# A change to a kernel

A Trainium2 kernel in raw Bass. Each change is traced through the code before it is run; then its result is given, and at the end why.

## The kernel

This version passes the check below. Parts that the changes do not touch are left out, as marked.

~~~python
import concourse.bass as bass
from concourse import mybir
from contextlib import ExitStack
def early_fusion_kernel(nc: bass.Bass, patches, txt, convT, conv_bias, cls, pos, inT, dw_rows, dw_b, xpT, dtT, dt_b,
                        a_logs, d_skip, outT, router_w, router_b, w1, w2, w3, out):
    f32, bf16, u32, i32 = mybir.dt.float32, mybir.dt.bfloat16, mybir.dt.uint32, mybir.dt.int32
    ALU, ACT, AX = mybir.AluOpType, mybir.ActivationFunctionType, mybir.AxisListType
    B = patches.shape[0]
    KC = patches.shape[2]
    NPOS = patches.shape[3]
    NTXT = txt.shape[1]
    D = txt.shape[2]
    DH = D // 2
    L = NPOS + NTXT
    J = outT.shape[1]
    NS = a_logs.shape[2]
    RANK = (dtT.shape[0] - 64) if dtT.shape[0] > 64 else dtT.shape[0]
    E = router_w.shape[2]
    HID = w1.shape[3]
    HC = HID // 128
    T = B * L
    EPS = 1e-5
    ROWS = [(NPOS + 1) // 2, NPOS // 2, NTXT]
    OFF = [0, ROWS[0], NPOS]
    R0 = ROWS[0]
    NT = 3 * B
    NX = ((T + 127) // 128 * 128 - E) // 128 + E
    NH = NT // 2
    h0_d = nc.dram_tensor("h0", (B, R0, 3 * D), f32, kind="Internal").ap()
    xh_d = nc.dram_tensor("rows", (T + 128, 2 * D), f32, kind="Internal").ap()
    bc_d = nc.dram_tensor("bc_rows", (2, 4 * NS, L), f32, kind="Internal").ap()
    top = ExitStack()
    with top:
        def sem(name):
            return top.enter_context(nc.semaphore(name))
        def sb(stack, name, shape, dt=f32):
            return stack.enter_context(nc.sbuf_tensor(name, shape, dt))
        def ps(stack, name, shape):
            return stack.enter_context(nc.psum_tensor(name, shape, f32))
        ident = sb(top, "ident", [128, 128])
        zero_s = sb(top, "zero_s", [128, D])
        lg = sb(top, "lg", [128, NT, E])
        tri = sb(top, "tri", [128, 128])
        ones = sb(top, "ones", [128, 128])
        cols = sb(top, "cols", [128, 128])
        tok1 = sb(top, "tok1", [128, NT])
        dummy1 = sb(top, "dummy1", [128, 1])
        outside = sb(top, "outside", [128, 3])
        prio = sb(top, "prio", [128, E])
        start_f = sb(top, "start_f", [1, NX])
        rb_s = sb(top, "rb_s", [128, E])
        xh = [sb(top, f"xh{p}", [R0, 3, 2 * D]) for p in range(2)]
# ... lines 53 to 83 left out
        UN = 2 * NS
        LP = L + 1
        POOL_N = [n for n in range(NS - 2) if n % 3 == 1]
        NP = len(POOL_N)
        ND = NS - NP
        RING = 4
        RINGP = 2
        HALVES = [(0, 512), (512, J * L)]
        SLOTS = 8
        AHEAD = 4
# ... lines 94 to 116 left out
        s3 = ExitStack()
# ... lines 118 to 122 left out
        best = sb(s3, "best", [128, NT])
        prob = sb(s3, "prob", [128, NT])
        onehot = sb(s3, "onehot", [128, NT, E])
        place = sb(s3, "place", [128, NT, E])
        cnt = sb(s3, "cnt", [128, E, NT + 1])
        keep = sb(s3, "keep", [128, E, NT + 1])
        cum = sb(s3, "cum", [128, E, NT + 1])
# ... lines 130 to 134 left out
        row_f = sb(s3, "row_f", [128, NT])
        tile_f = sb(s3, "tile_f", [128, NT])
        texp = sb(s3, "texp", [1, NX])
        texp_i = sb(s3, "texp_i", [1, NX], i32)
        RQ = 8
        pick_row = [sb(s3, f"pick_row{n}", [128, 128]) for n in range(RQ)]
        pick_tile = [sb(s3, f"pick_tile{n}", [128, 2, NX]) for n in range(RQ)]
        empty = sb(s3, "empty", [128, NX])
        idx_f = sb(s3, "idx_f", [128, NX])
        idx_u = sb(s3, "idx_u", [128, NX], u32)
        prob_s = sb(s3, "prob_s", [128, NX])
        NXS = 6
        NOS = 3
        xs = [sb(s3, f"xs{n}", [128, 2 * D]) for n in range(NXS)]
        xsT = [sb(s3, f"xsT{p}", [DH, 2, 128]) for p in range(2)]
        g1 = [sb(s3, f"g1_{p}", [128, HID]) for p in range(2)]
        act_s = [sb(s3, f"act_s{p}", [128, HID]) for p in range(2)]
        actT = [sb(s3, f"actT{p}", [128, HC, 128]) for p in range(2)]
        ys = [sb(s3, f"ys{p}", [128, D], bf16) for p in range(2)]
        o_s = [sb(s3, f"o_s{n}", [128, D]) for n in range(NOS)]
# ... lines 155 to 161 left out
        rank_ps, cnt_ps, inv_ps = up_ps[:, 0, :, :], up_ps[:, 1, :, :], dn_ps
# ... lines 163 to 197 left out
        xh_out = [sem(f"xh_out{p}") for p in range(2)]
        consts = sem("consts")
        pad_out = sem("pad_out")
        ln2 = sem("ln2")
        wr_in = sem("wr_in")
        route = sem("route")
        mark_ok = sem("mark_ok")
        rexp = sem("rexp")
        rank_ok = sem("rank_ok")
        row_ok = sem("row_ok")
        tile_ok = sem("tile_ok")
        inv_ok = sem("inv_ok")
        idx_ok = sem("idx_ok")
        xs_in = [sem(f"xs_in{n}") for n in range(NXS)]
        xsT_ps = sem("xsT_ps")
# ... lines 213 to 223 left out
        W2_DMAS = 11
        W3_DMAS = 3
        SET2 = 14
        CONSTS = 12
        ROUTE_HOT = 7
        ROUTE_SLOT = 27
        block = top.enter_context(nc.Block())
        USES = [(1, "x", 0, 0), (2, "x", 1, 0), (3, "x", 2, 0), (7, "o", 0, 0), (7, "o", 1, 0), (9, "e", 0, 0),
                (10, "e", 1, 0), (12, "s", 0, 0), (13, "o", 2, 0), (15, "dt", 0, 0), (16, "bc", 0, 0),
# ... lines 233 to 235 left out
        def nth(kind, j):
            return [(u[1], u[2], u[3]) for u in USES].index((kind, j, 0))
        X_LAST, O_LAST, S_LAST, E_LAST = nth("x", 2), nth("o", 2), nth("s", 1), nth("e", 1)
        BC, Z_LAST, T_LAST = nth("bc", 0), nth("z", 2), nth("t", 1)
        AHEAD_OF = {"s": -2, "l": -2, "o": -1, "z": 0, "x": 1, "dt": 1, "bc": 1, "p": 1, "e": 2, "t": 2}
        SG_AT, SILU_AT, GATE_AT, DELTA0_AT, DELTA1_AT = (5, 6, 8, 10), 11, 0, 24, 0
        SOFT_AT = {20: (0, 0), 21: (0, 1), 30: (1, 0), 31: (1, 1)}
        LN_AT = {13: (0, 3), 14: (3, 4), 15: (4, 6), 16: (6, 7), 18: (7, 11), 24: (11, 13)}
        LN_OPS = 13
        LN2_AT = {14: (0, 1), 16: (1, 2), 22: (2, 3), 23: (3, 5), 26: (5, 6), 27: (6, 7), 29: (7, 8), 31: (8, 12)}
        LN2_OPS = 12
        def first_uses(b):
            return [u[1:] for u in USES if u[1] in ("e", "t")] if b is not None else []
        NO = 3
        FRONT = [u[1:] for u in USES if AHEAD_OF[u[1]] == 1]
        BEFORE = [(0, u) for u in first_uses(0)] + [(0, u) for u in FRONT] + [(1, u) for u in first_uses(1)]
        AFTER = [(B - 2, ("s", 0, 0)), (B - 2, ("s", 1, 0)), (B - 2, ("l", 0, 0)), (B - 1, ("o", 0, 0)), (B - 1, ("o", 1, 0)),
                 (B - 1, ("o", 2, 0)), (B - 1, ("s", 0, 0)), (B - 1, ("s", 1, 0)), (B - 1, ("l", 0, 0))]
        def active(i, kind):
            return 0 <= i + AHEAD_OF[kind] < B
        def number(i, n):
            if not isinstance(i, int):
                return number(2, 0) - 2 * len(USES) + len(USES) * i + n
            held = sum(active(b, u[1]) for b in range(i) for u in USES)
            return len(BEFORE) + held + sum(active(i, u[1]) for u in USES[:n] if i < B)
        def bank(i, n, par):
            return number(i if isinstance(i, int) else 4 + par, n) % 2
        def uses_at(i, unit):
            return [(n, kind, j, k) for n, (a, kind, j, k) in enumerate(USES)
                    if a == unit and (not isinstance(i, int) or active(i, kind))]
        def before_number(b, kind, j):
            return [(a, u[0], u[1]) for a, u in BEFORE].index((b, kind, j))
        def is_first(i):
            return isinstance(i, int) and i == 0
        def is_last(i):
            return isinstance(i, int) and i == B - 1
        def has(i, kind):
            return not isinstance(i, int) or active(i, kind)
        def on_pool(u):
            return u % NS in POOL_N
        def on_dve(u):
            return not on_pool(u)
        def dve_units(i, u):
            return 2 * ND * i + sum(1 for v in range(u) if not on_pool(v))
        def pool_units(i, u):
            return 2 * NP * i + sum(1 for v in range(u) if on_pool(v))
        def unit_at(i, u):
            return (i + u // UN, u % UN)
        def is_unit(i, u):
            i, u = unit_at(i, u)
            return not isinstance(i, int) or 0 <= i < B
        def all_batches(eng, body):
            body(0, 0, 0)
            body(1, 1, 0)
            with eng.Fori(1, (B - 4) // 2) as g:
                body(2 * g, 0, g)
                body(2 * g + 1, 1, g)
            for i in range(B - 4, B):
                body(i, i % 2, i // 2)
        @block.sync
        def _(sp):
            def load_xt(b):
                sp.dma_start(xt[:, :, :], patches[b]).then_inc(xt_in, 16)
            def load_txt(b):
                sp.dma_start(h0[0:NTXT, 2, :], txt[b]).then_inc(txt_in, 16)
            sp.dma_start(convT_s[:, :, :], convT).then_inc(w1_in, 16)
            load_xt(0)
            sp.dma_start(posb[:, 0, :], pos[0:R0]).then_inc(w1_in, 16)
            sp.dma_start(posb[0:ROWS[1], 1, :], pos[R0:NPOS]).then_inc(w1_in, 16)
            sp.dma_start(emb_bias[1:R0, 0, :], conv_bias[0:R0 - 1]).then_inc(w1_in, 16)
            sp.dma_start(emb_bias[0:1, 0, :], cls).then_inc(w1_in, 16)
            sp.dma_start(emb_bias[0:ROWS[1], 1, :], conv_bias[0:ROWS[1]]).then_inc(w1_in, 16)
            sp.wait_ge(clear1, 2)
            load_txt(0)
# ... lines 310 to 314 left out
            def store_h0(b):
                sp.wait_ge(ln1, LN_OPS * b + 2)
                sp.dma_start(h0_d[b], h0[:, :, :].rearrange("r t d -> r (t d)")).then_inc(h0_out, 16)
            def next_txt(b):
                sp.wait_ge(ln1, LN_OPS * b)
                load_txt(b)
            def fill_pads():
                sp.wait_ge(consts, 1)
                for a in range(2):
                    sp.dma_start(xh_d[T:T + 128, D * a:D * a + D], zero_s[:, :]).then_inc(pad_out, 16)
                sp.dma_start(rb_s[:, :], router_b).then_inc(wr_in, 16)
            def load_res(i, p):
                sp.dma_start(xh[p][:, :, D:2 * D], h0_d[i].rearrange("r (t d) -> r t d", t=3)).then_inc(hres_in[p], 16)
            def store_xh(b, p):
                sp.wait_ge(ln2, LN2_OPS * b + LN2_OPS)
                for t in range(3):
                    sp.dma_start(xh_d[bass.ds(L * b + OFF[t], ROWS[t]), :], xh[p][0:ROWS[t], t, :]).then_inc(xh_out[p], 16)
            def store_bc(b, p, count):
                sp.wait_ge(misc_free, count)
                sp.dma_start(bc_d[p], bc_sb[:, :]).then_inc(bc_out, 16)
            def load_bc(i, k, p):
                j, n = (i, 0) if k == 1 else (i - 1, NS)
                if not is_first(i):
                    sp.wait_ge(dbu_ok, UN * j + n)
                if k == 0:
                    sp.wait_ge(bc_out, 16 * i + 16)
                sp.dma_start(b_all[k][:, :, :], bc_d[p, 2 * NS * k:2 * NS * k + NS].unsqueeze(0)
                             .to_broadcast([128, NS, L])).then_inc(b_in[k], 16)
                if not is_first(i):
                    sp.wait_ge(hc_free, dve_units(j, n) + 1)
                sp.dma_start(c_all[k][:, :, :], bc_d[p, 2 * NS * k + NS:2 * NS * k + 2 * NS].unsqueeze(0)
                             .to_broadcast([128, NS, L])).then_inc(c_in[k], 16)
            def body(i, p, g):
                load_bc(i, 1, p)
                if has(i, "s"):
                    store_xh(i - 2, p)
                    sp.wait_ge(xh_out[p], 48 * g)
                sp.wait_ge(h0_out, 16 * i + 16)
                load_res(i, p)
# ... lines 354 to 381 left out
            sp.wait_ge(scan_ok, UN * B)
            sp.dma_start(w3_s, w3).then_inc(w3_in, 16)
            store_xh(B - 1, 1)
        @block.gpsimd
        def _(gp):
            gp.memset(zero_s[:, :], 0.0).then_inc(consts, 1)
            gp.memset(ident[:, :], 0.0).then_inc(gp_set, 1)
            gp.memset(ones[:, :], 1.0).then_inc(gp_set, 1)
            gp.memset(outside[:, :], 0.0).then_inc(gp_set, 1)
            gp.wait_ge(gp_set, 3)
            gp.affine_select(out=ident[:, :], in_=ident[:, :], compare_op=ALU.not_equal, fill=1.0, base=0,
                             pattern=[[-1, 128]], channel_multiplier=1).then_inc(gp_set, 1)
            gp.affine_select(out=tri[:, :], in_=ones[:, :], compare_op=ALU.is_gt, fill=0.0, base=0,
                             pattern=[[1, 128]], channel_multiplier=-1).then_inc(consts, 1)
            for t in range(3):
                gp.affine_select(out=outside[:, t:t + 1], in_=outside[:, t:t + 1], compare_op=ALU.is_gt, fill=1000.0,
                                 base=ROWS[t], pattern=[[0, 1]], channel_multiplier=-1).then_inc(consts, 1)
                gp.iota(tok1[:, t:NT:3], pattern=[[L, B]], base=OFF[t] + 1, channel_multiplier=1,
                        allow_small_or_imprecise_dtypes=True).then_inc(consts, 1)
            gp.iota(start_f[:, :], pattern=[[128, NX]], base=0, channel_multiplier=0,
                    allow_small_or_imprecise_dtypes=True).then_inc(consts, 1)
            gp.iota(prio[:, :], pattern=[[-1, E]], base=E, channel_multiplier=0,
                    allow_small_or_imprecise_dtypes=True).then_inc(consts, 1)
            gp.iota(cols[:, :], pattern=[[1, 128]], base=0, channel_multiplier=0,
                    allow_small_or_imprecise_dtypes=True).then_inc(consts, 1)
            gp.iota(dummy1[:, :], pattern=[[1, 1]], base=T + 1, channel_multiplier=1,
                    allow_small_or_imprecise_dtypes=True).then_inc(consts, 1)
            gp.wait_ge(set2, SET2)
            gp.memset(dbu_s[:, :, :, 0:1], 0.0).then_inc(pads, 1)
            def delta_du(i, k):
                gp.wait_ge(sp_ln, 2 * i + k + 1)
                if not is_first(i):
                    gp.wait_ge(da_ok, UN * (i - 1) + NS * k + NS)
                gp.tensor_tensor(delta[:, k, :, :], relx[:, :, :], absx[:, :, :], ALU.add).then_inc(delta_ok, 1)
                gp.wait_ge(delta_ok, 2 * i + k + 1)
                gp.wait_ge(u_ok, i + 1)
                if not is_first(i):
                    gp.wait_ge(dbu_ok, UN * (i - 1) + NS * k + NS)
                gp.tensor_tensor(du[:, k, :, :], delta[:, k, :, :], u_s[:, :, :], ALU.mult).then_inc(du_ok, 1)
            def times_sigmoid(i):
                gp.wait_ge(sg_ok, i + 1)
                if not is_first(i):
                    gp.wait_ge(skip_ok, i)
                    gp.wait_ge(du_ok, 2 * i)
                gp.tensor_tensor(u_s[:, :, :], relx[:, :, :], absx[:, :, :], ALU.mult).then_inc(u_ok, 1)
            def times_b(i, u):
                k, n = u // NS, u % NS
# ... lines 429 to 443 left out
            def times_c(i, u):
                k, n = u // NS, u % NS
                if n == POOL_N[0]:
                    gp.wait_ge(c_in[k], 16 * i + 16)
                gp.wait_ge(scan_ok, UN * i + u + 1)
                m = pool_units(0, u)
                if not (is_first(i) and m < RINGP):
                    gp.wait_ge(hp_free, pool_units(i, u) - RINGP + 1)
                gp.tensor_tensor(hp[:, m % RINGP, :].rearrange("p (j t) -> p j t", j=J), dbu_s[:, u % SLOTS, :, 1:LP],
                                 c_all[k][:, n:n + 1, :].to_broadcast([128, J, L]), ALU.mult).then_inc(hp_full, 1)
            def body(i, p, g):
                for u in range(UN):
                    if u == DELTA1_AT:
                        delta_du(i, 1)
                    if u == SILU_AT and not is_last(i):
                        times_sigmoid(i + 1)
                    if u == DELTA0_AT and not is_last(i):
                        delta_du(i + 1, 0)
                    if u % 2 == 0 and is_unit(i, u + AHEAD):
                        times_b(*unit_at(i, u + AHEAD))
                    if u and on_pool(u - 1):
                        times_c(i, u - 1)
# ... lines 466 to 475 left out
            gp.memset(keep[:, :, 0:1], 0.0).then_inc(mark_ok, 1)
            gp.wait_ge(consts, CONSTS - 1)
            gp.wait_ge(route, ROUTE_SLOT)
            for c in range(NT):
                if c >= RQ:
                    gp.wait_ge(inv_ok, c - RQ + 1)
                gp.tensor_scalar(pick_row[c % RQ][:, :], cols[:, :], row_f[:, c:c + 1], None, ALU.is_equal)\
                  .then_inc(row_ok, 1)
            def gather(t):
                if t >= NXS:
                    gp.wait_ge(o_ok, t - NXS + 1)
                gp.indirect_dma_start(xs[t % NXS][:, :], None, xh_d,
                                      bass.IndirectOffsetOnAxis(ap=idx_u[:, t:t + 1], axis=0)).then_inc(xs_in[t % NXS], 16)
            def scatter(t):
                gp.wait_ge(o_ok, t + 1)
                if t > 0:
                    gp.wait_ge(o_out[(t - 1) % NOS], 16 * ((t - 1) // NOS) + 16)
                gp.indirect_dma_start(out, bass.IndirectOffsetOnAxis(ap=idx_u[:, t:t + 1], axis=0),
                                      o_s[t % NOS][:, :], None).then_inc(o_out[t % NOS], 16)
            gp.wait_ge(idx_ok, 3)
            for p in range(2):
                gp.wait_ge(xh_out[p], 48 * (B // 2))
            gp.wait_ge(pad_out, 32)
            for t in range(3):
                gather(t)
            for t in range(NX + 2):
# ... lines 502 to 505 left out
            for n in range(NOS):
                gp.wait_ge(o_out[n], 16 * len(range(n, NX, NOS)))
        @block.scalar
        def _(act):
            act.preload_act_table_set("natural_log_exp_and_others")
            act.wait_ge(clear1, 6)
            def take(count, bk, kind, j, k, b, p):
                act.wait_ge(misc_full, count + 1)
                m = misc[:, bk, :]
                if kind == "x":
                    if j == 0 and not is_first(b):
                        act.wait_ge(delta_ok, 2 * b)
                    act.activation(relx[:, j, :], m[:, 0:L], ACT.Identity, bias=dwb[:, j:j + 1]).then_inc(misc_free, 1)
                elif kind == "o":
                    act.activation(xh[p][0:ROWS[j], j, D:2 * D], m[0:ROWS[j], 0:D], ACT.Copy,
                                   accum_out=lst2[0:ROWS[j], 0, j:j + 1]).then_inc(misc_free, 1)
                elif kind == "s":
                    act.activation(x2T[:, j, :], m[0:DH, 0:L], ACT.Copy).then_inc(misc_free, 1)
# ... lines 524 to 585 left out
            def norm2(b, p, a, z, o_last):
                c = LN2_OPS * b
                mean, rstd, shift = lst2[:, 1, :], lst2[:, 4, :], lst2[:, 5, :]
                for op in range(a, z):
                    if op == 0:
                        act.wait_ge(misc_free, o_last + 1)
                        act.activation(mean, lst2[:, 0, :], ACT.Copy, scale=-1.0 / D).then_inc(ln2, 1)
                    elif op < 4:
                        t = op - 1
                        act.wait_ge(ln2, c + 1)
                        act.activation(junk[0:ROWS[t], t, :], xh[p][0:ROWS[t], t, D:2 * D], ACT.Square,
                                       bias=mean[0:ROWS[t], t:t + 1], accum_out=lst2[0:ROWS[t], 2, t:t + 1]).then_inc(ln2, 1)
                    elif op == 4:
                        act.wait_ge(ln2, c + 4)
                        act.activation(lst2[:, 3, :], lst2[:, 2, :], ACT.Ln, scale=1.0 / D, bias=c_eps[:, :]).then_inc(ln2, 1)
                    elif op == 5:
                        act.wait_ge(ln2, c + 5)
                        act.activation(rstd, lst2[:, 3, :], ACT.Exp, scale=-0.5).then_inc(ln2, 1)
                    elif op < 9:
                        t = op - 6
                        act.wait_ge(ln2, c + 6)
                        act.activation(shift[:, t:t + 1], mean[:, t:t + 1], ACT.Copy, scale=rstd[:, t:t + 1]).then_inc(ln2, 1)
                    else:
                        t = op - 9
                        act.wait_ge(ln2, c + 9)
                        act.activation(xh[p][0:ROWS[t], t, 0:D], xh[p][0:ROWS[t], t, D:2 * D], ACT.Identity,
                                       scale=rstd[0:ROWS[t], t:t + 1], bias=shift[0:ROWS[t], t:t + 1]).then_inc(ln2, 1)
            def soft(nxt, k, step):
                c = 4 * (2 * nxt + k)
                if step == 0:
                    act.wait_ge(sp_exp, c + 3)
                    act.activation(absx[:, :, :], absx[:, :, :], ACT.Exp, scale=-1.0).then_inc(sp_exp, 1)
                else:
                    act.wait_ge(sp_exp, c + 4)
                    act.activation(absx[:, :, :], absx[:, :, :], ACT.Ln, bias=1.0).then_inc(sp_ln, 1)
# ... lines 621 to 680 left out
            for n, (b, (kind, j, k)) in enumerate(AFTER):
                c = number(B, 0) + n
                take(c, c % 2, kind, j, k, b, b % 2)
                if kind == "o" and j == 2:
                    norm2(b, b % 2, 0, LN2_OPS, c)
            act.wait_ge(route, 4)
            act.activation(lt[:, :, :], lt[:, :, :], ACT.Exp).then_inc(rexp, 1)
            def xsT_copy(t):
                act.wait_ge(xsT_ps, t + 1)
                if t >= 2:
                    act.wait_ge(up_ok, t - 1)
                act.activation(xsT[t % 2][:, :, :], tr3[0:DH, t % 2, 0:256].rearrange("p (a b) -> p a b", a=2),
                               ACT.Copy).then_inc(xsT_ok, 1)
# ... lines 694 to 710 left out
        def _(pe):
# ... lines 712 to 777 left out
            def sums_after(u):
                return [v for v in (u - 1, u - 3) if 0 <= v < UN and on_pool(v) == (v == u - 3)]
            LATE = [v for u in range(UN, UN + 3) for v in sums_after(u)]
# ... lines 781 to 793 left out
            def skip(i):
                if not is_first(i):
                    pe.wait_ge(gated, i)
                for j in range(J):
                    for n, (a, b) in enumerate(HALVES):
                        a, b = max(a, L * j), min(b, L * j + L)
                        if a < b:
                            mm = pe.matmul(y_ps[:, a:b], diag_d[:, j, :], u_s[:, j, a - L * j:b - L * j],
                                           start=(j == 0 or a == 512), stop=False)
                mm.then_inc(skip_ok, 1)
# ... lines 804 to 825 left out
            for n, (b, (kind, j, k)) in enumerate(AFTER):
                c = number(B, 0) + n
                put(c, c % 2, kind, j, k, b, b % 2, b // 2, 0, c)
            pe.wait_ge(route, ROUTE_HOT)
            pe.wait_ge(misc_free, number(B, 0) + len(AFTER))
            for ops, out_ps in ((tri, rank_ps), (ones, cnt_ps)):
                for n in range(2):
                    mm = pe.matmul(out_ps[:, n, 0:NH * E], ops[:, :],
                                   onehot[:, NH * n:NH * n + NH, :].rearrange("p t e -> p (t e)"), start=True, stop=True)
                mm.then_inc(rank_ok, 1)
            for c in range(NT):
                pe.wait_ge(row_ok, c + 1)
                pe.wait_ge(tile_ok, c + 1)
                pe.matmul(inv_ps[:, 0:2 * NX], pick_row[c % RQ][:, :],
                          pick_tile[c % RQ][:, :, :].rearrange("p a t -> p (a t)"),
                          start=(c == 0), stop=(c == NT - 1)).then_inc(inv_ok, 1)
            def expert_of(t):
                return pe.value_load(texp_i[0:1, t:t + 1], min_val=0, max_val=E - 1)
            def transpose_x(t):
                pe.wait_ge(xs_in[t % NXS], 16 * (t // NXS) + 16)
                if t >= 2:
                    pe.wait_ge(xsT_ok, t - 1)
                for h in range(2):
                    mm = pe.transpose(tr3[0:DH, t % 2, 128 * h:128 * h + 128], xs[t % NXS][:, DH * h:DH * h + DH],
                                      ident[:, :])
                mm.then_inc(xsT_ps, 1)
            pe.wait_ge(w3_in, 16 * W3_DMAS)
            pe.wait_ge(idx_ok, 4)
# ... lines 854 to 888 left out
        def _(dve):
# ... lines 890 to 914 left out
            def gate(i, p):
                dve.wait_ge(hc_free, dve_units(i, UN))
                dve.wait_ge(hp_free, pool_units(i, UN))
                dve.wait_ge(misc_free, number(i, Z_LAST) + 1)
                dve.tensor_tensor(yg[:, :, :], y_ps[:, 0:J * L].rearrange("p (j t) -> p j t", j=J), z_s[:, :, :], ALU.mult).then_inc(gated, 1)
            def scan(i, u):
                k = u // NS
                dve.wait_ge(dbu_ok, UN * i + u + 1)
                dve.wait_ge(da_ok, UN * i + u + 1)
                a = da_ps[:, u % 2, 0:J * LP]
                b = dbu_s[:, u % SLOTS, :, :].rearrange("p j t -> p (j t)")
                o = b if on_pool(u) else a
                if k == 1:
                    a, b, o = a[:, ::-1], b[:, ::-1], o[:, ::-1]
                dve.tensor_tensor_scan(o, a, b, 0.0, ALU.mult, ALU.add).then_inc(scan_ok, 1)
            def times_c(i, u, p):
                k, n = u // NS, u % NS
                if n == 0:
                    dve.wait_ge(c_in[k], 16 * i + 16)
                m = dve_units(0, u)
                if not (is_first(i) and m < RING):
                    dve.wait_ge(hc_free, dve_units(i, u) - RING + 1)
                dve.wait_ge(scan_ok, UN * i + u + 1)
                h = da_ps[:, u % 2, 0:J * LP].rearrange("p (j t) -> p j t", j=J)[:, :, 1:LP]
                dve.tensor_tensor(hc[:, (m + 2 * ND * p) % RING, :].rearrange("p (j t) -> p j t", j=J), h, c_all[k][:, n:n + 1, :].to_broadcast([128, J, L]), ALU.mult)\
                   .then_inc(hc_full, 1)
            def body(i, p, g):
                for u in range(UN):
                    scan(i, u)
                    if not on_pool(u):
                        times_c(i, u, p)
                    if u == GATE_AT and not is_first(i):
                        gate(i - 1, 1 - p)
# ... lines 948 to 951 left out
            def step(ins):
                ins.then_inc(route, 1)
                done[0] += 1
                dve.wait_ge(route, done[0])
            def over_e(x):
                return x.unsqueeze(2).to_broadcast([128, NT, E])
            dve.wait_ge(misc_free, number(B, 0) + len(AFTER))
            dve.wait_ge(wr_in, 16)
            dve.wait_ge(consts, CONSTS)
            step(dve.tensor_tensor(lg[:, :, :], lg[:, :, :], rb_s[:, :].unsqueeze(1).to_broadcast([128, NT, E]), ALU.add))
            step(dve.tensor_reduce(lmax[:, :], lg[:, :, :], AX.X, ALU.max))
# ... lines 963 to 965 left out
            step(dve.tensor_reduce(best[:, :], onehot[:, :, :], AX.X, ALU.max))
            step(dve.tensor_tensor(best[:, :].rearrange("p (b t) -> p b t", t=3), best[:, :].rearrange("p (b t) -> p b t", t=3),
                                   outside[:, :].unsqueeze(1).to_broadcast([128, B, 3]), ALU.add))
            step(dve.tensor_tensor(onehot[:, :, :], onehot[:, :, :], over_e(best[:, :]), ALU.is_equal))
            assert done[0] == ROUTE_HOT
            dve.wait_ge(rexp, 1)
            step(dve.tensor_reduce(lmax[:, :], lt[:, :, :], AX.X, ALU.add))
            step(dve.reciprocal(prob[:, :], lmax[:, :]))
            dve.wait_ge(mark_ok, 3)
            dve.wait_ge(rank_ok, 2)
            for n in range(2):
                step(dve.tensor_copy(cnt[:, :, 1 + NH * n:1 + NH * n + NH],
# ... lines 978 to 986 left out
                step(dve.tensor_tensor(place[:, NH * n:NH * n + NH, :], rank_ps[:, n, 0:NH * E].rearrange("p (t e) -> p t e", e=E),
                                       cum[:, :, NH * n:NH * n + NH].rearrange("p e t -> p t e"), ALU.add))
            step(dve.tensor_tensor(place[:, :, :], place[:, :, :], ends[:, 0:E].unsqueeze(1).to_broadcast([128, NT, E]), ALU.add))
            step(dve.tensor_tensor(place[:, :, :], place[:, :, :], onehot[:, :, :], ALU.mult))
            step(dve.tensor_reduce(slot_f[:, :], place[:, :, :], AX.X, ALU.add))
            step(dve.tensor_copy(slot_i[:, 0, :], slot_f[:, :]))
            step(dve.tensor_scalar(slot_i[:, 1, :], slot_i[:, 0, :], 127, None, ALU.bitwise_and))
            step(dve.tensor_scalar(slot_i[:, 2, :], slot_i[:, 0, :], 7, None, ALU.logical_shift_right))
            step(dve.tensor_copy(tile_f[:, :], slot_i[:, 2, :]))
            step(dve.tensor_tensor(row_f[:, :].rearrange("p (b t) -> p b t", t=3), slot_i[:, 1, :].rearrange("p (b t) -> p b t", t=3),
                                   outside[:, :].unsqueeze(1).to_broadcast([128, B, 3]), ALU.add))
            assert done[0] == ROUTE_SLOT, (done[0], ROUTE_SLOT)
            for c in range(NT):
                if c >= RQ:
                    dve.wait_ge(inv_ok, c - RQ + 1)
                dve.tensor_scalar(pick_tile[c % RQ][:, 0, :], cols[:, 0:NX], tile_f[:, c:c + 1], tok1[:, c:c + 1],
                                  ALU.is_equal, ALU.mult)
                dve.tensor_scalar(pick_tile[c % RQ][:, 1, :], cols[:, 0:NX], tile_f[:, c:c + 1], prob[:, c:c + 1],
                                  ALU.is_equal, ALU.mult).then_inc(tile_ok, 1)
            step(dve.memset(texp[:, :], 0.0))
            for e in range(1, E):
                step(dve.scalar_tensor_tensor(texp[:, :], start_f[:, :], ends[0:1, e:e + 1], texp[:, :],
                                              ALU.is_ge, ALU.add))
            dve.wait_ge(inv_ok, NT)
            step(dve.tensor_scalar(empty[:, :], inv_ps[:, 0:NX], 0.0, dummy1[:, :], ALU.is_equal, ALU.mult))
            step(dve.scalar_tensor_tensor(idx_f[:, :], inv_ps[:, 0:NX], -1.0, empty[:, :], ALU.add, ALU.add))
            dve.tensor_copy(idx_u[:, :], idx_f[:, :]).then_inc(idx_ok, 3)
            dve.tensor_copy(prob_s[:, :], inv_ps[:, NX:2 * NX]).then_inc(route, 1)
            dve.tensor_copy(texp_i[:, :], texp[:, :]).then_inc(idx_ok, 1)
            for t in range(NX + 2):
                if t < NX:
                    dve.wait_ge(g1_ok, t + 1)
                    if t >= 2:
                        dve.wait_ge(actT_ps, t - 1)
                    dve.tensor_tensor(act_s[t % 2][:, :], g1[t % 2][:, :], up_ps[:, t % 2, 1, :], ALU.mult).then_inc(act_ok, 1)
                if t >= 2:
                    v = t - 2
                    dve.wait_ge(dn_ok, v + 1)
                    dve.tensor_copy(ys[v % 2][:, :], dn_ps[:, 0:D]).then_inc(ys_ok, 1)
                    dve.wait_ge(ys_ok, v + 1)
                    if v == 0:
                        dve.wait_ge(route, done[0] + 1)
                    if v >= NOS:
                        dve.wait_ge(o_out[v % NOS], 16 * (v // NOS))
                    dve.wait_ge(xs_in[v % NXS], 16 * (v // NXS) + 16)
                    dve.scalar_tensor_tensor(o_s[v % NOS][:, :], ys[v % 2][:, :], prob_s[:, v:v + 1],
                                             xs[v % NXS][:, D:2 * D], ALU.mult, ALU.add).then_inc(o_ok, 1)
_INS = ["patches", "txt", "convT", "conv_bias", "cls", "pos", "inT", "dw_rows", "dw_b", "xpT", "dtT", "dt_b", "a_logs",
        "d_skip", "outT", "router_w", "router_b", "w1", "w2", "w3"]
def kernel(x, txt, L0_tok_conv_w, L0_tok_conv_b, L0_tok_cls_token, L0_tok_pos_emb, L0_attn_in_proj_w, L0_attn_conv_w,
# ... lines 1037 to 1041 left out
    B, C, H, W = x.shape
    D, _, P, _ = L0_tok_conv_w.shape
    n = H // P
    DH, J = D // 2, L0_attn_out_proj_w.shape[1] // 128
    R = L0_attn_dt_proj_w.shape[2]
    S = L0_attn_A_logs.shape[1]
    E, _, HID = L0_ffn_w1.shape
# ... lines 1049 to 1053 left out
    rows = [xw[k, R:] for k in range(2)] + [xw[0, :R], np.zeros((64 - R, xw.shape[2]), f), xw[1, :R]]
# ... lines 1055 to 1057 left out
    def by_block(a, *rest):
        return np.asarray(a).reshape(-1, 128, *rest).transpose(1, 0, *range(2, 2 + len(rest)))
# ... lines 1060 to 1083 left out
    for name in _INS:
        a = np.ascontiguousarray(arrays[name])
        feeds[f"in_{name}"] = a
        args.append(nc.dram_tensor(f"in_{name}", a.shape, mybir.dt.from_np(a.dtype), kind="ExternalInput").ap())
    L = n * n + 1 + txt.shape[1]
    out = nc.dram_tensor("out", (B * L + 128, D), mybir.dt.float32, kind="ExternalOutput").ap()
# ... lines 1090 to 1093 left out
~~~

## The check

Each version is built for the chip and then run in the instruction-level simulator with its race detector on. The run must end, and the outputs must be finite and agree with the reference within bounds. A version can fail by a data race, a semaphore race, a deadlock, NaN or inf, wrong values, a read of memory that it has not written, or a refusal by the build. The simulator fills memory that was never written with NaN and refuses most reads of bytes that still belong to an earlier tile.

## Change 1, to the kernel above

~~~diff
--- before.py
+++ after.py
@@ -27,7 +27,8 @@
     NX = ((T + 127) // 128 * 128 - E) // 128 + E
     NH = NT // 2
     h0_d = nc.dram_tensor("h0", (B, R0, 3 * D), f32, kind="Internal").ap()
-    xh_d = nc.dram_tensor("rows", (T + 128, 2 * D), f32, kind="Internal").ap()
+    W = 2 * D + 1
+    xh_d = nc.dram_tensor("rows", (T + 128, W), f32, kind="Internal").ap()
     bc_d = nc.dram_tensor("bc_rows", (2, 4 * NS, L), f32, kind="Internal").ap()
     top = ExitStack()
     with top:
@@ -40,10 +41,11 @@
         ident = sb(top, "ident", [128, 128])
         zero_s = sb(top, "zero_s", [128, D])
         lg = sb(top, "lg", [128, NT, E])
-        tri = sb(top, "tri", [128, 128])
+        tri = sb(top, "tri", [128, 128], bf16)
         ones = sb(top, "ones", [128, 128])
         cols = sb(top, "cols", [128, 128])
-        tok1 = sb(top, "tok1", [128, NT])
+        ones_b = sb(top, "ones_b", [128, 128], bf16)
+        tok = sb(top, "tok", [128, NT, 2])
         dummy1 = sb(top, "dummy1", [128, 1])
         outside = sb(top, "outside", [128, 3])
         prio = sb(top, "prio", [128, E])
@@ -123,6 +125,7 @@
         best = sb(s3, "best", [128, NT])
         prob = sb(s3, "prob", [128, NT])
         onehot = sb(s3, "onehot", [128, NT, E])
+        chosen = sb(s3, "chosen", [128, NT, E], bf16)
         place = sb(s3, "place", [128, NT, E])
         cnt = sb(s3, "cnt", [128, E, NT + 1])
         keep = sb(s3, "keep", [128, E, NT + 1])
@@ -136,16 +139,18 @@
         tile_f = sb(s3, "tile_f", [128, NT])
         texp = sb(s3, "texp", [1, NX])
         texp_i = sb(s3, "texp_i", [1, NX], i32)
-        RQ = 8
-        pick_row = [sb(s3, f"pick_row{n}", [128, 128]) for n in range(RQ)]
-        pick_tile = [sb(s3, f"pick_tile{n}", [128, 2, NX]) for n in range(RQ)]
+        GT = 8
+        NG = NT // GT
+        is_tile = [sb(s3, f"is_tile{n}", [128, GT, NX], bf16) for n in range(2)]
+        row_d = [sb(s3, f"row_d{n}", [128, GT, 128]) for n in range(2)]
+        pick_row = [sb(s3, f"pick_row{n}", [128, GT, 128], bf16) for n in range(2)]
+        pick_tile = [sb(s3, f"pick_tile{n}", [128, GT, 2, NX], bf16) for n in range(2)]
         empty = sb(s3, "empty", [128, NX])
         idx_f = sb(s3, "idx_f", [128, NX])
         idx_u = sb(s3, "idx_u", [128, NX], u32)
-        prob_s = sb(s3, "prob_s", [128, NX])
         NXS = 6
         NOS = 3
-        xs = [sb(s3, f"xs{n}", [128, 2 * D]) for n in range(NXS)]
+        xs = [sb(s3, f"xs{n}", [128, W]) for n in range(NXS)]
         xsT = [sb(s3, f"xsT{p}", [DH, 2, 128]) for p in range(2)]
         g1 = [sb(s3, f"g1_{p}", [128, HID]) for p in range(2)]
         act_s = [sb(s3, f"act_s{p}", [128, HID]) for p in range(2)]
@@ -206,6 +211,9 @@
         rank_ok = sem("rank_ok")
         row_ok = sem("row_ok")
         tile_ok = sem("tile_ok")
+        same_ok = sem("same_ok")
+        dist_ok = sem("dist_ok")
+        prob_out = sem("prob_out")
         inv_ok = sem("inv_ok")
         idx_ok = sem("idx_ok")
         xs_in = [sem(f"xs_in{n}") for n in range(NXS)]
@@ -224,8 +232,9 @@
         W2_DMAS = 11
         W3_DMAS = 3
         SET2 = 14
-        CONSTS = 12
+        CONSTS = 16
         ROUTE_HOT = 7
+        ROUTE_PROB = 9
         ROUTE_SLOT = 27
         block = top.enter_context(nc.Block())
         USES = [(1, "x", 0, 0), (2, "x", 1, 0), (3, "x", 2, 0), (7, "o", 0, 0), (7, "o", 1, 0), (9, "e", 0, 0),
@@ -320,15 +329,15 @@
                 load_txt(b)
             def fill_pads():
                 sp.wait_ge(consts, 1)
-                for a in range(2):
-                    sp.dma_start(xh_d[T:T + 128, D * a:D * a + D], zero_s[:, :]).then_inc(pad_out, 16)
+                for a, w in ((0, D), (D, D), (2 * D, W - 2 * D)):
+                    sp.dma_start(xh_d[T:T + 128, a:a + w], zero_s[:, 0:w]).then_inc(pad_out, 16)
                 sp.dma_start(rb_s[:, :], router_b).then_inc(wr_in, 16)
             def load_res(i, p):
                 sp.dma_start(xh[p][:, :, D:2 * D], h0_d[i].rearrange("r (t d) -> r t d", t=3)).then_inc(hres_in[p], 16)
             def store_xh(b, p):
                 sp.wait_ge(ln2, LN2_OPS * b + LN2_OPS)
                 for t in range(3):
-                    sp.dma_start(xh_d[bass.ds(L * b + OFF[t], ROWS[t]), :], xh[p][0:ROWS[t], t, :]).then_inc(xh_out[p], 16)
+                    sp.dma_start(xh_d[bass.ds(L * b + OFF[t], ROWS[t]), 0:2 * D], xh[p][0:ROWS[t], t, :]).then_inc(xh_out[p], 16)
             def store_bc(b, p, count):
                 sp.wait_ge(misc_free, count)
                 sp.dma_start(bc_d[p], bc_sb[:, :]).then_inc(bc_out, 16)
@@ -382,6 +391,10 @@
             sp.wait_ge(scan_ok, UN * B)
             sp.dma_start(w3_s, w3).then_inc(w3_in, 16)
             store_xh(B - 1, 1)
+            sp.wait_ge(route, ROUTE_PROB)
+            for t in range(3):
+                sp.dma_start(xh_d[0:T, 2 * D:2 * D + 1].rearrange("(b l) o -> l b o", l=L)[OFF[t]:OFF[t] + ROWS[t], :, :],
+                             prob[0:ROWS[t], t:NT:3].unsqueeze(2), allow_slow_non_contiguous=True).then_inc(prob_out, 16)
         @block.gpsimd
         def _(gp):
             gp.memset(zero_s[:, :], 0.0).then_inc(consts, 1)
@@ -391,12 +404,16 @@
             gp.wait_ge(gp_set, 3)
             gp.affine_select(out=ident[:, :], in_=ident[:, :], compare_op=ALU.not_equal, fill=1.0, base=0,
                              pattern=[[-1, 128]], channel_multiplier=1).then_inc(gp_set, 1)
-            gp.affine_select(out=tri[:, :], in_=ones[:, :], compare_op=ALU.is_gt, fill=0.0, base=0,
+            gp.tensor_copy(ones_b[:, :], ones[:, :]).then_inc(consts, 1)
+            gp.wait_ge(consts, 2)
+            gp.affine_select(out=tri[:, :], in_=ones_b[:, :], compare_op=ALU.is_gt, fill=0.0, base=0,
                              pattern=[[1, 128]], channel_multiplier=-1).then_inc(consts, 1)
             for t in range(3):
                 gp.affine_select(out=outside[:, t:t + 1], in_=outside[:, t:t + 1], compare_op=ALU.is_gt, fill=1000.0,
                                  base=ROWS[t], pattern=[[0, 1]], channel_multiplier=-1).then_inc(consts, 1)
-                gp.iota(tok1[:, t:NT:3], pattern=[[L, B]], base=OFF[t] + 1, channel_multiplier=1,
+                gp.iota(tok[:, t:NT:3, 0], pattern=[[1, B]], base=1, channel_multiplier=0,
+                        allow_small_or_imprecise_dtypes=True).then_inc(consts, 1)
+                gp.iota(tok[:, t:NT:3, 1], pattern=[[0, B]], base=OFF[t] - L // 2, channel_multiplier=1,
                         allow_small_or_imprecise_dtypes=True).then_inc(consts, 1)
             gp.iota(start_f[:, :], pattern=[[128, NX]], base=0, channel_multiplier=0,
                     allow_small_or_imprecise_dtypes=True).then_inc(consts, 1)
@@ -404,7 +421,7 @@
                     allow_small_or_imprecise_dtypes=True).then_inc(consts, 1)
             gp.iota(cols[:, :], pattern=[[1, 128]], base=0, channel_multiplier=0,
                     allow_small_or_imprecise_dtypes=True).then_inc(consts, 1)
-            gp.iota(dummy1[:, :], pattern=[[1, 1]], base=T + 1, channel_multiplier=1,
+            gp.iota(dummy1[:, :], pattern=[[1, 1]], base=T + L - L // 2, channel_multiplier=1,
                     allow_small_or_imprecise_dtypes=True).then_inc(consts, 1)
             gp.wait_ge(set2, SET2)
             gp.memset(dbu_s[:, :, :, 0:1], 0.0).then_inc(pads, 1)
@@ -476,11 +493,12 @@
             gp.memset(keep[:, :, 0:1], 0.0).then_inc(mark_ok, 1)
             gp.wait_ge(consts, CONSTS - 1)
             gp.wait_ge(route, ROUTE_SLOT)
-            for c in range(NT):
-                if c >= RQ:
-                    gp.wait_ge(inv_ok, c - RQ + 1)
-                gp.tensor_scalar(pick_row[c % RQ][:, :], cols[:, :], row_f[:, c:c + 1], None, ALU.is_equal)\
-                  .then_inc(row_ok, 1)
+            for g in range(NG):
+                c = GT * g
+                if g >= 2:
+                    gp.wait_ge(row_ok, 2 * g - 2)
+                gp.tensor_tensor(row_d[g % 2][:, :, :], cols[:, :].unsqueeze(1).to_broadcast([128, GT, 128]),
+                                 row_f[:, c:c + GT].unsqueeze(2).to_broadcast([128, GT, 128]), ALU.subtract).then_inc(dist_ok, 1)
             def gather(t):
                 if t >= NXS:
                     gp.wait_ge(o_ok, t - NXS + 1)
@@ -495,7 +513,8 @@
             gp.wait_ge(idx_ok, 3)
             for p in range(2):
                 gp.wait_ge(xh_out[p], 48 * (B // 2))
-            gp.wait_ge(pad_out, 32)
+            gp.wait_ge(pad_out, 48)
+            gp.wait_ge(prob_out, 48)
             for t in range(3):
                 gather(t)
             for t in range(NX + 2):
@@ -685,6 +704,13 @@
                     norm2(b, b % 2, 0, LN2_OPS, c)
             act.wait_ge(route, 4)
             act.activation(lt[:, :, :], lt[:, :, :], ACT.Exp).then_inc(rexp, 1)
+            for g in range(NG):
+                act.wait_ge(dist_ok, g + 1)
+                act.activation(row_d[g % 2][:, :, :], row_d[g % 2][:, :, :], ACT.Abs).then_inc(row_ok, 1)
+                act.wait_ge(row_ok, 2 * g + 1)
+                if g >= 2:
+                    act.wait_ge(inv_ok, g - 1)
+                act.activation(pick_row[g % 2][:, :, :], row_d[g % 2][:, :, :], ACT.Relu, scale=-1.0, bias=1.0).then_inc(row_ok, 1)
             def xsT_copy(t):
                 act.wait_ge(xsT_ps, t + 1)
                 if t >= 2:
@@ -828,17 +854,19 @@
                 put(c, c % 2, kind, j, k, b, b % 2, b // 2, 0, c)
             pe.wait_ge(route, ROUTE_HOT)
             pe.wait_ge(misc_free, number(B, 0) + len(AFTER))
-            for ops, out_ps in ((tri, rank_ps), (ones, cnt_ps)):
+            for ops, out_ps in ((tri, rank_ps), (ones_b, cnt_ps)):
                 for n in range(2):
                     mm = pe.matmul(out_ps[:, n, 0:NH * E], ops[:, :],
-                                   onehot[:, NH * n:NH * n + NH, :].rearrange("p t e -> p (t e)"), start=True, stop=True)
+                                   chosen[:, NH * n:NH * n + NH, :].rearrange("p t e -> p (t e)"), start=True, stop=True)
                 mm.then_inc(rank_ok, 1)
-            for c in range(NT):
-                pe.wait_ge(row_ok, c + 1)
-                pe.wait_ge(tile_ok, c + 1)
-                pe.matmul(inv_ps[:, 0:2 * NX], pick_row[c % RQ][:, :],
-                          pick_tile[c % RQ][:, :, :].rearrange("p a t -> p (a t)"),
-                          start=(c == 0), stop=(c == NT - 1)).then_inc(inv_ok, 1)
+            for g in range(NG):
+                pe.wait_ge(row_ok, 2 * g + 2)
+                pe.wait_ge(tile_ok, g + 1)
+                for c in range(GT):
+                    mm = pe.matmul(inv_ps[:, 0:2 * NX], pick_row[g % 2][:, c, :],
+                                   pick_tile[g % 2][:, c, :, :].rearrange("p a t -> p (a t)"),
+                                   start=(g == 0 and c == 0), stop=(g == NG - 1 and c == GT - 1))
+                mm.then_inc(inv_ok, 1)
             def expert_of(t):
                 return pe.value_load(texp_i[0:1, t:t + 1], min_val=0, max_val=E - 1)
             def transpose_x(t):
@@ -966,11 +994,12 @@
             step(dve.tensor_reduce(best[:, :], onehot[:, :, :], AX.X, ALU.max))
             step(dve.tensor_tensor(best[:, :].rearrange("p (b t) -> p b t", t=3), best[:, :].rearrange("p (b t) -> p b t", t=3),
                                    outside[:, :].unsqueeze(1).to_broadcast([128, B, 3]), ALU.add))
-            step(dve.tensor_tensor(onehot[:, :, :], onehot[:, :, :], over_e(best[:, :]), ALU.is_equal))
+            step(dve.tensor_tensor(chosen[:, :, :], onehot[:, :, :], over_e(best[:, :]), ALU.is_equal))
             assert done[0] == ROUTE_HOT
             dve.wait_ge(rexp, 1)
             step(dve.tensor_reduce(lmax[:, :], lt[:, :, :], AX.X, ALU.add))
             step(dve.reciprocal(prob[:, :], lmax[:, :]))
+            assert done[0] == ROUTE_PROB
             dve.wait_ge(mark_ok, 3)
             dve.wait_ge(rank_ok, 2)
             for n in range(2):
@@ -987,7 +1016,7 @@
                 step(dve.tensor_tensor(place[:, NH * n:NH * n + NH, :], rank_ps[:, n, 0:NH * E].rearrange("p (t e) -> p t e", e=E),
                                        cum[:, :, NH * n:NH * n + NH].rearrange("p e t -> p t e"), ALU.add))
             step(dve.tensor_tensor(place[:, :, :], place[:, :, :], ends[:, 0:E].unsqueeze(1).to_broadcast([128, NT, E]), ALU.add))
-            step(dve.tensor_tensor(place[:, :, :], place[:, :, :], onehot[:, :, :], ALU.mult))
+            step(dve.tensor_tensor(place[:, :, :], place[:, :, :], chosen[:, :, :], ALU.mult))
             step(dve.tensor_reduce(slot_f[:, :], place[:, :, :], AX.X, ALU.add))
             step(dve.tensor_copy(slot_i[:, 0, :], slot_f[:, :]))
             step(dve.tensor_scalar(slot_i[:, 1, :], slot_i[:, 0, :], 127, None, ALU.bitwise_and))
@@ -996,22 +1025,24 @@
             step(dve.tensor_tensor(row_f[:, :].rearrange("p (b t) -> p b t", t=3), slot_i[:, 1, :].rearrange("p (b t) -> p b t", t=3),
                                    outside[:, :].unsqueeze(1).to_broadcast([128, B, 3]), ALU.add))
             assert done[0] == ROUTE_SLOT, (done[0], ROUTE_SLOT)
-            for c in range(NT):
-                if c >= RQ:
-                    dve.wait_ge(inv_ok, c - RQ + 1)
-                dve.tensor_scalar(pick_tile[c % RQ][:, 0, :], cols[:, 0:NX], tile_f[:, c:c + 1], tok1[:, c:c + 1],
-                                  ALU.is_equal, ALU.mult)
-                dve.tensor_scalar(pick_tile[c % RQ][:, 1, :], cols[:, 0:NX], tile_f[:, c:c + 1], prob[:, c:c + 1],
-                                  ALU.is_equal, ALU.mult).then_inc(tile_ok, 1)
+            for g in range(NG):
+                c = GT * g
+                if g >= 2:
+                    dve.wait_ge(inv_ok, g - 1)
+                dve.tensor_tensor(is_tile[g % 2][:, :, :], cols[:, 0:NX].unsqueeze(1).to_broadcast([128, GT, NX]),
+                                  tile_f[:, c:c + GT].unsqueeze(2).to_broadcast([128, GT, NX]), ALU.is_equal).then_inc(same_ok, 1)
+                dve.wait_ge(same_ok, g + 1)
+                dve.tensor_tensor(pick_tile[g % 2][:, :, :, :], is_tile[g % 2][:, :, :].unsqueeze(2).to_broadcast([128, GT, 2, NX]),
+                                  tok[:, c:c + GT, :].unsqueeze(3).to_broadcast([128, GT, 2, NX]), ALU.mult).then_inc(tile_ok, 1)
             step(dve.memset(texp[:, :], 0.0))
             for e in range(1, E):
                 step(dve.scalar_tensor_tensor(texp[:, :], start_f[:, :], ends[0:1, e:e + 1], texp[:, :],
                                               ALU.is_ge, ALU.add))
-            dve.wait_ge(inv_ok, NT)
+            dve.wait_ge(inv_ok, NG)
             step(dve.tensor_scalar(empty[:, :], inv_ps[:, 0:NX], 0.0, dummy1[:, :], ALU.is_equal, ALU.mult))
-            step(dve.scalar_tensor_tensor(idx_f[:, :], inv_ps[:, 0:NX], -1.0, empty[:, :], ALU.add, ALU.add))
+            step(dve.scalar_tensor_tensor(empty[:, :], empty[:, :], float(L // 2 - L), inv_ps[:, NX:2 * NX], ALU.add, ALU.add))
+            step(dve.scalar_tensor_tensor(idx_f[:, :], inv_ps[:, 0:NX], float(L), empty[:, :], ALU.mult, ALU.add))
             dve.tensor_copy(idx_u[:, :], idx_f[:, :]).then_inc(idx_ok, 3)
-            dve.tensor_copy(prob_s[:, :], inv_ps[:, NX:2 * NX]).then_inc(route, 1)
             dve.tensor_copy(texp_i[:, :], texp[:, :]).then_inc(idx_ok, 1)
             for t in range(NX + 2):
                 if t < NX:
@@ -1024,12 +1055,10 @@
                     dve.wait_ge(dn_ok, v + 1)
                     dve.tensor_copy(ys[v % 2][:, :], dn_ps[:, 0:D]).then_inc(ys_ok, 1)
                     dve.wait_ge(ys_ok, v + 1)
-                    if v == 0:
-                        dve.wait_ge(route, done[0] + 1)
                     if v >= NOS:
                         dve.wait_ge(o_out[v % NOS], 16 * (v // NOS))
                     dve.wait_ge(xs_in[v % NXS], 16 * (v // NXS) + 16)
-                    dve.scalar_tensor_tensor(o_s[v % NOS][:, :], ys[v % 2][:, :], prob_s[:, v:v + 1],
+                    dve.scalar_tensor_tensor(o_s[v % NOS][:, :], ys[v % 2][:, :], xs[v % NXS][:, 2 * D:2 * D + 1],
                                              xs[v % NXS][:, D:2 * D], ALU.mult, ALU.add).then_inc(o_ok, 1)
 _INS = ["patches", "txt", "convT", "conv_bias", "cls", "pos", "inT", "dw_rows", "dw_b", "xpT", "dtT", "dt_b", "a_logs",
         "d_skip", "outT", "router_w", "router_b", "w1", "w2", "w3"]
~~~

### Trace

1. The hunks in order.
- `xh_d` grows from 2*D to W = 2*D+1 columns.
- `tri` becomes bf16, `ones_b` (bf16) is new, and `tok` [128, NT, 2] replaces `tok1`.
- `chosen` (bf16) is new.
- Rings of 8 `pick_row`/`pick_tile` become 2 slots of GT=8 chunks, with `is_tile` and `row_d` added. `prob_s` goes, and `xs` widens to W.
- Semaphores `same_ok`, `dist_ok`, `prob_out` are new. CONSTS becomes 16 and ROUTE_PROB is 9.
- `fill_pads` issues three pad DMAs, `store_xh` writes columns 0:2*D, and SP stores `prob` into column 2*D.
- Pool gets new constants, a `row_d` loop, and waits `pad_out` 48 and `prob_out` 48.
- ScalarE gets an Abs/Relu loop on `row_d`.
- TensorE uses `ones_b`, `chosen`, and grouped inverse matmuls.
- VectorE gets `chosen`, grouped pick_tile, new index arithmetic, and the scale read from `xs`.

2. Does `consts` still add up? The increments are zero_s 1, ones_b 2, tri 3, then three trips of outside, tok 0 and tok 1 (3*3 = 9) giving 12, start_f 13, prio 14, cols 15, dummy1 16. CONSTS = 16 agrees. Pool's `gp.wait_ge(consts, CONSTS - 1)` is 15, which is met at cols, the operand it reads. `gp.wait_ge(consts, 2)` before `tri` can only be met by zero_s and ones_b together, because tri has not been issued. `ones_b` itself reads `ones` after `gp_set` 3. `fill_pads` waits for 1: the ones_b copy stands behind `gp.wait_ge(gp_set, 3)`, but zero_s is not in `gp_set`. Could ones_b's increment arrive before zero_s completes? Each Pool core works its own share in queue order, and an instruction completes when all eight are done, so zero_s completes first.

3. Who orders TensorE's reads of `tri` and `ones_b`? PE waits `route` 7, and VectorE's first step stands behind `dve.wait_ge(consts, CONSTS)`. All constants precede it. `chosen` is the seventh step, and `assert done[0] == ROUTE_HOT` confirms that. Both matmul operands are bf16. The values are 0 and 1 and the sums are fp32 in PSUM, so ranks and counts are exact.

4. Does anything still need the old `onehot`? The printed readers after the mark are the two matmuls and the `place` multiply, both switched to `chosen`. Lines 978 to 986 are left out and are not guessed at.

5. `row_d` handshake. g=0: Pool writes slot 0, dist_ok 1. ScalarE waits 1, Abs gives row_ok 1, waits 1, Relu gives row_ok 2. g=1 uses slot 1, ending at row_ok 4. g=2: Pool waits `row_ok` 2*2-2 = 2, the Relu of g=0, the last reader of slot 0. g=5: Pool waits 8, the Relu of g=3, same slot 1. At the last g the wait is 2*NG-2-2, the Relu of NG-3. Only ScalarE increments `row_ok`, and it waits between Abs and Relu, so each value has one meaning.

6. `pick_row` and `pick_tile` reuse. At g=2 ScalarE and VectorE wait `inv_ok` 1, which follows the eighth matmul of group 0. Matmuls complete in program order, so one increment covers all eight. At g=5 the wait is 4, groups 0 to 3. PE waits `row_ok` 2g+2 (Relu of g done) and `tile_ok` g+1. `is_tile` at g=2 overwrites bytes read by VectorE's g=0 product; `inv_ok` 1 implies `tile_ok` 1, so that read is over. The product waits `same_ok` g+1. No cycle: PE group g needs only production g, which needs only PE group g-2.

7. Do groups cover every chunk? NG = NT // GT with NT = 3*B, so B must be a multiple of 8. The value of B is not printed. `all_batches` and NH show that it is even and at least 4, not that it is a multiple of 8. The last flag `g == NG - 1` would be well formed even with a remainder, so a bad B would silently lose tokens. This stays a small open risk.

8. Is the one-hot right? Relu(1 - |cols - row|) is 1 at distance 0 and 0 at any integer distance of 1 or more. Rows outside a chunk carry +1000 in `row_f`, so |d| is at least 873 and the result is 0. Abs is a filler function present in every table set by the Trainium skill's ScalarE LUT page, so it adds no missing-table hazard beside Exp and Ln.

9. bf16 exactness of the token. tok 0 = b+1, exact up to 256. tok 1 = OFF[t]+p-L//2. For valid rows this lies between -(L//2) and L-1-L//2, below 256 in magnitude since L is at most 3*128 = 384. Each slot gets one contribution, so PSUM holds the exact value.

10. Index arithmetic. Filled slot: `empty` = 0 + (L//2 - L) + (off - L//2) = off - L, and idx = L*(b+1) + off - L = L*b + off. Empty slot: T + L - L//2 + p + L//2 - L + 0 = T + p, times-L term 0. That lies in [T, T+127], inside both xh_d and out. Each instruction has one PSUM input. `inv_ps` reads end before `idx_ok` 4, which PE waits for before further work, so removing `prob_s` opens nothing.

11. The prob column. SP waits `route` 9; steps 8 and 9 are the reduction and the reciprocal, asserted by `ROUTE_PROB`. Column 2*D is stored for l in [OFF[t], OFF[t]+ROWS[t]) and all b; the three ranges tile 0..L-1. Source is [ROWS, B, 1] and destination [ROWS, B, 1], same order. `store_xh` may still be in flight but touches columns 0:2*D only. Pad rows get column 2*D from `zero_s[:, 0:1]`. Gather waits `xh_out`, `pad_out` 48 (3*16) and `prob_out` 48, each a full total. So every byte of a gathered row is written and landed.

12. Would the build refuse the one-column DMAs? The prob stores carry `allow_slow_non_contiguous=True`; the pad store with w=1 does not. Its last dim is one element at step 1 on both sides, and its row pitch is the leading dim, as for any column slice. No printed line shows a rule that refuses it, but this is the builder behaviour least settled here.

13. Could SP's new wait hang? It is issued after w3 and the last `store_xh`. Route 9 needs rexp and misc_free, neither of which needs SP's later work. The gather is downstream of it. No cycle.

14. Removed waits. `dve.wait_ge(route, done[0] + 1)` guarded `prob_s`. The scalar is now `xs[...][:, 2*D:2*D+1]`, read after the `xs_in` wait, and the slot is refilled only after `o_ok`. It is fp32 on the same partitions as in1.

15. Operands. The widest tensor_tensor has three free dims, [GT, 2, NX], which fits a three-dim layout. Pool's subtract is SBUF only. Space: `row_d` adds 2*8*128*4 = 8192 bytes; pick_row stays 4096; `is_tile`, `chosen` and `tok` add a few KiB. The total cannot be formed. `keep` and neighbours shift by `chosen`'s size; the Pool memsets' earlier waits are partly left out.

16. Forecast. No fault was found in the printed lines. The remaining risks are the unflagged pad-column DMA, the divisibility of NT by 8, and the SBUF total. The riskiest new access is the gather of column 2*D, closed by `gp.wait_ge(prob_out, 48)`. The version is expected to pass.

Verdict before the run: it passes the check (chance of passing: 80 in 100).

### Result

The version was refused by the build.

~~~text
ValueError: Your last dimension for rows ap.ap=[[385, 128]] isn't contiguous! This results in O(n) DMAs for 1 element each. Fix or silence with `dma_start(..., allow_slow_non_contiguous=True)` or `with nc.allow_non_contiguous_dma(reason=...)`, which add [1, 1] padding
  line 1119, in kernel: early_fusion_kernel(nc, *args, out)
  line 304, in early_fusion_kernel: @block.sync
  line 380, in _: fill_pads()
  line 333, in fill_pads: sp.dma_start(xh_d[T:T + 128, a:a + w], zero_s[:, 0:w]).then_inc(pad_out, 16)
~~~

## Trying a fix

Step 12 named this risk: line 333's third trip, `(2 * D, W - 2 * D)`, stores one column without the flag. `[[385, 128]]` is W's pitch over 128 pad rows, its one-element dimension gone. Resplitting columns D to W keeps every run contiguous, `zero_s` unchanged and the total 48.

~~~diff
--- before.py
+++ after.py
@@ -330,5 +330,5 @@
             def fill_pads():
                 sp.wait_ge(consts, 1)
-                for a, w in ((0, D), (D, D), (2 * D, W - 2 * D)):
+                for a, w in ((0, D), (D, DH), (D + DH, W - D - DH)):
                     sp.dma_start(xh_d[T:T + 128, a:a + w], zero_s[:, 0:w]).then_inc(pad_out, 16)
                 sp.dma_start(rb_s[:, :], router_b).then_inc(wr_in, 16)
~~~

With W = 385, D is 192 and DH 96, so the widths are 192, 96 and 97. They cover every column once, and each fits in `zero_s`. Three DMAs still give `pad_out` 48. The prob stores are one-element runs by nature and already carry their flag. The refusal may have hidden a left-out reader of `onehot`, or NT not divisible by 8; a pass remains likely. Chance of passing: 82 in 100.

The patched version passed the check.

The run confirms that the resplit is accepted and that the results stay within bounds in the simulator; the patched version was not run on a chip. It cures the fault for the check: no pad store is one column wide any more, the same bytes are filled, and `pad_out` still reaches 48. No overlap and no part of the change is given up. The `prob` stores remain one-element runs under their flag.

## Why change 1 failed

The rule comes from the message: in raw Bass, a DMA pattern whose last remaining dimension is not contiguous, here the row pitch of 385, counts as one transfer per element, and the builder refuses it unless the call opts in. Before the change both pad stores were D columns wide, so a contiguous last dimension always remained. The `prob` stores opt in; the pad store did not.

On a chip. The build refuses this version, so no program exists and nothing reaches a chip.

The trace in hindsight. Step 12 had the right line and closed it wrongly: "Its last dim is one element at step 1 on both sides, and its row pitch is the leading dim, as for any column slice. No printed line shows a rule that refuses it". It assumed that a size-one dimension still counts as the last. The printed diff argued otherwise: it writes `allow_slow_non_contiguous=True` on the `prob` stores, whose destination `[OFF[t]:OFF[t] + ROWS[t], :, :]` also ends in a dimension of size one. A flag of that name on those single-column stores and none on the pad store was the evidence. The Trainium skill's page on DMA also warns that a non-contiguous last dim lowers to one descriptor per element.

Step 16 repeats the mistake of step 12: "No fault was found in the printed lines" is false, because the pad store was a printed line and the build refused it.

Step 7 left B open; the patched version keeps the same grouping and passed, so NT's divisibility did no harm in the check.

To carry over. When a DMA in raw Bass moves a single column of a wider DRAM row, check it as a pattern whose last dimension is a pitch and not a contiguous run: it needs a split that leaves a contiguous run, the flag that accepts one-element runs, or `with nc.allow_non_contiguous_dma(reason=...)`. If one single-column store carries `allow_slow_non_contiguous=True`, look for a sibling without it.
